# A change to a kernel

A Trainium2 kernel in raw Bass. Each change is traced through the code before it is run; then its result is given, and at the end why.

## The inputs

From the reference program:

~~~python
kernel_name = 'mk_conv_preact_d4_conv_nchw64_r2_c9aec5'
~~~

The reference program's inputs, by name, type and shape:

~~~text
x: float32 [4, 32, 96, 96]
L0_conv_w_qkv: float32 [96, 32]
L0_conv_rel_h: float32 [1, 14, 1, 4]
L0_conv_rel_w: float32 [1, 1, 14, 4]
L1_conv_W_ih: float32 [512, 32]
L1_conv_W_hh: float32 [512, 128]
L1_conv_b_ih: float32 [512]
L1_conv_b_hh: float32 [512]
L1_conv_W_lin: float32 [32, 128]
L1_conv_b_lin: float32 [32]
L2_conv_p_w: float32 [18, 32, 3, 3]
L2_conv_p_b: float32 [18]
L2_conv_m_w: float32 [9, 32, 3, 3]
L2_conv_m_b: float32 [9]
L2_conv_conv_w: float32 [32, 32, 3, 3]
L3_conv_M: float32 [8, 8]
~~~

## The kernel

This version passes the check below. Parts that the changes do not touch are left out, as marked.

~~~python
import itertools
from contextlib import ExitStack
import concourse.bass as bass
from concourse import mybir
F32 = mybir.dt.float32
BF16 = mybir.dt.bfloat16
I32 = mybir.dt.int32
U32 = mybir.dt.uint32
ALU = mybir.AluOpType
ACT = mybir.ActivationFunctionType
AX = mybir.AxisListType
P = 128
B, C, H, W = 4, 32, 96, 96
J = 4
R = H // J
HALO = 3
XR = R + 2 * HALO
GN_EPS = 1e-5
BLOCK = 8
WIN = BLOCK + 2 * HALO
HEADS = 4
D = C // HEADS
NB = 6
KEYS = WIN * WIN
HKEYS = KEYS // 2
HWIN = WIN // 2
QS = BLOCK * BLOCK
SCOLS = NB * BLOCK + 2 * HALO
NTERM = 6
ROWS = NTERM * 2 * D
NT = R // BLOCK
NG = 2 * NT
NU = NG * J
KR = 4
SLOTS = (3, 2, 2, 2)
PSLOTS = 4
K_TERMS = (slice(0, 3), slice(3, 5), slice(5, 6))
STORES = 6
HID = 128
CHUNKS = ((0, 8), (8, 24), (24, 48), (48, 96))
CHUNK = max(b - a for a, b in CHUNKS)
LIN = 8
GATE_OF = (1, 2, 0, 3)
BOTH_GATE_OF = (2, 0, 1, 3)
WARM = 4
HIST = 16
NTAP = 9
PADW = W + 2
NOFF = 2 * NTAP
NOUT = NOFF + NTAP
BLK = 32
NCOL = W // BLK
TROWS = R + 2
TABLE = TROWS * PADW * J
MROWS = 8
CH = MROWS * NCOL
OFFSET_ROWS = ((4, 8, 8, 4), (8, 8, 8), (8, 8, 8), (8, 8, 8))
CHUNK_OF = [(p, sum(rows[:m]), rows[m]) for p, rows in enumerate(OFFSET_ROWS) for m in range(len(rows))]
CHUNKS_UPTO = [sum(len(rows) for rows in OFFSET_ROWS[:p]) for p in range(B + 1)]
UNITS = R * NCOL
UNIT_AT = [(n, u) for n, (_, _, rows) in enumerate(CHUNK_OF) for u in range(rows * NCOL)]
GUNITS = NCOL
NGRP = UNITS // GUNITS
GN = GUNITS * BLK
ADDS = 2
NADD = NGRP // ADDS
SLOTS2 = 4
RING = 6
TURNS = [(r, r + 1) for r in range(1, R + 2, 2)] + [(0,)]
HIGH_ORDER = [i + 1 - 2 * (i % 2) for i in range(len(TURNS) - 2)] + [len(TURNS) - 2]
HIGH_AT = {i: n + 1 for n, i in enumerate(HIGH_ORDER)}
TSTORES = ((1, 4, 2, 2), (4, 9, 4, 6), (9, 17, 8, 10), (17, 24, 12, 12), (24, 26, 13, 13), (0, 1, 14, 13))
BS = 8
PAIR = 2 * BS
NPAIR = W // PAIR
FIRST = 4
HALVES = ((0, FIRST), (FIRST, NPAIR))
USES = ((("q", 0), ("o", 0), ("o", 1)), (("k", 0), ("k", 1)), (("v", 0), ("v", 1)), (("v", 2),))
def use_at(G, b, s):
    if s >= len(USES[b]):
        return None
    kind, i = USES[b][s]
    of = {"q": G + 2, "k": G + 2, "v": G + 1, "o": G - 1}[kind]
    return (kind, of, i) if 0 <= of < NG else None
def last_use(G, b, s):
    if s:
        return use_at(G, b, s - 1)
    return use_at(G, b - 1, 2) if b else None
def misc_order():
    order = []
# ... lines 91 to 95 left out
    for U in range(NU):
        for s in range(3):
            if s == 2 and U + 2 < NU:
                order.append(("max", U + 2, 0))
            if use_at(U // J, U % J, s):
                order.append(use_at(U // J, U % J, s))
    return order + [("o", NG - 1, 0), ("o", NG - 1, 1)]
MISC = misc_order()
NM = len(MISC)
MISC_NUMBER = {use: n for n, use in enumerate(MISC)}
def prep_points(p):
    return TABLE_POINTS + 2 * len(OFFSET_ROWS[p])
def due_parts():
    stages = [(6 + 3 * NU + W + prep_points(0), 0)]
    for p in range(1, B):
        stages += [(6 + 3 * NU, ATTENDED[p]), (W, STEPPED[p]), (prep_points(p), PREPARED[p])]
    stages += [(NT + 1, SHARED[0]), (NT + 1, SHARED[1]), (REST[0], SHARED[1] + REST[0]), (NT + 1, SHARED[2]),
               (REST[1] - FLUSH, B * UNITS), (FLUSH, B * UNITS)]
    due, done = [], 0
    for n, upto in stages:
        due += [PARTS * done + PARTS * (upto - done) * (i + 1) // n for i in range(n)]
        done = upto
    return due
def first_point(due, units):
    return next(i for i, n in enumerate(due) if n >= PARTS * units)
def convolution_points(due):
    convolve_at, add_at = [], []
    for k in range(B * NGRP):
        at = first_point(due, GUNITS * (k + 1)) + 2
        if k % ADDS == 0 and k:
            at = max(at, add_at[-1] + 1)
        convolve_at.append(at)
        if k % ADDS == ADDS - 1:
            add_at.append(at + 2)
    return convolve_at, add_at
PARTS = 3
TABLE_POINTS = 4
FLUSH = 8
ATTENDED = (0, 28, 95, 167)
STEPPED = (0, 59, 127, 199)
PREPARED = (0, 66, 138, 210)
SHARED = (213, 216, 230)
REST = (10, 58 + FLUSH)
DUE = due_parts()
CONVOLVE_AT, ADD_AT = convolution_points(DUE)
def network(nc, x_in, l0, l1, l2, l3, out):
# ... lines 142 to 145 left out
    tables = [nc.dram_tensor(f"sample_table{p}", [TABLE, 4 * C], F32, kind="Internal").ap() for p in range(B)]
    k_parts = nc.dram_tensor("k_parts", [2, P, NTERM, NB * KEYS], BF16, kind="Internal").ap()
    q_parts = nc.dram_tensor("q_parts", [2, P, NTERM, NB * 2 * QS], BF16, kind="Internal").ap()
    x_parts = nc.dram_tensor("x_parts", [P, 3, W, R], BF16, kind="Internal").ap()
    ctx = ExitStack()
    with ctx:
        def sb(name, shape, dt=F32, where=ctx):
            return where.enter_context(nc.sbuf_tensor(name, shape, dt))
        def sem(name):
            return ctx.enter_context(nc.semaphore(name))
# ... lines 156 to 194 left out
        with ExitStack() as a0:
            strip = sb("strip", [P, 2, WIN, SCOLS], where=a0)
            xwin = sb("xwin", [P, NB, KEYS], where=a0)
            k32 = sb("k32", [P, NB, KEYS], where=a0)
            kp = sb("kp", [P, 3, NB, KEYS], BF16, where=a0)
            q32 = sb("q32", [P, NB, 2, QS], where=a0)
            qp = sb("qp", [P, 3, NB, 2, QS], BF16, where=a0)
            kst = sb("kst", [P, KR, 2, NB, KEYS], BF16, where=a0)
            qst = sb("qst", [P, KR, 2, NB, 2, QS], BF16, where=a0)
            v = sb("v", [HKEYS, 2, NB * 2, J, HEADS, D + 1], where=a0)
            pt = sb("pt", [HKEYS, PSLOTS, 2, 2, 2 * QS], where=a0)
            mx = sb("mx", [P, 2, 2, NB], where=a0)
            mparts = sb("mparts", [2 * NB, 2, 2, P], BF16, where=a0)
# ... lines 208 to 212 left out
            part = sb("part", [P, 3, CHUNK, R], BF16, where=a1)
            sig = sb("sig", [HID, 3, W], where=a1)
            gc = sb("gc", [HID, 2, W], where=a1)
            prod = sb("prod", [HID, 2, W], where=a1)
            tcell = sb("tcell", [HID, W], where=a1)
            hist = sb("hist", [HID, HIST, W], where=a1)
            ones = sb("ones", [96, 2 * W], BF16, where=a1)
            whh = sb("whh", [HID, 4 * HID], where=a1)
            wlin = sb("wlin", [HID, C], where=a1)
        with ExitStack() as a2:
            near = sb("near", [P, TROWS + 1, PADW + 1], where=a2)
            tab = sb("tab", [PADW, TROWS, J, 4 * C], where=a2)
            base = sb("base", [P, UNITS, NOFF], where=a2)
            cw = sb("cw", [P, NTAP, J * BLK], where=a2)
            ot = sb("ot", [P, CH * BLK], where=a2)
            raw = sb("raw", [P, CH, BLK], where=a2)
            pos = sb("pos", [P, CH, NOFF], where=a2)
            posi = sb("posi", [P, CH, NOFF], I32, where=a2)
            flo = sb("flo", [P, CH, NOFF], where=a2)
            gt = sb("gt", [P, CH, NOFF], where=a2)
            frac = sb("frac", [P, CH, NOFF], where=a2)
            rest = sb("rest", [P, CH, NOFF], where=a2)
            mask = sb("mask", [P, CH, NTAP], where=a2)
            mx0 = sb("mx0", [P, CH, NTAP], where=a2)
            mx1 = sb("mx1", [P, CH, NTAP], where=a2)
        with ExitStack() as a3:
            xr = sb("xr", [P, 2, NPAIR, P], where=a3)
            xt = sb("xt", [P, 2, NPAIR, P], where=a3)
        bank0 = ctx.enter_context(nc.psum_tensor("bank0", [P, 512], F32))
        gates_all = ctx.enter_context(nc.psum_tensor("gates", [P, 2048], F32))
        last = [ctx.enter_context(nc.psum_tensor(f"bank{i}", [P, 512], F32)) for i in range(5, 8)]
        bank = [bank0[:, :]] + [gates_all[:, 512 * i:512 * (i + 1)] for i in range(4)] + [b[:, :] for b in last]
        out_ps = [bank[0][:, ADDS * GN * i:ADDS * GN * (i + 1)] for i in range(2)]
        mean_ps = bank[0][:, 2 * ADDS * GN:2 * ADDS * GN + 1]
        var_ps = bank[0][:, 2 * ADDS * GN + 1:2 * ADDS * GN + 2]
        s_ps = bank[1:3]
        st_ps = bank[3:6]
        pv_ps = bank[6]
        misc_ps = bank[7]
        last_ps = (bank[7], bank[1])
        gate = [bank[1 + n][:, 0:2 * W] for n in range(4)]
        warm_ps = bank[7][:, 0:2 * W]
        weight_ps = bank[5][:, 0:GUNITS * NTAP * 4]
        sum_ps = bank[5][:, GUNITS * NTAP * 4:GUNITS * NTAP * 4 + NTAP * C].rearrange("p (n c) -> p n c", c=C)
        lin_ps = [bank[5 if p == 0 else 7][:, 0:LIN * R] for p in range(B)]
        turn_ps = bank[1:5]
        off_ps = bank[6:8]
        t_ps = bank[1:3]
        o_ps = bank[3:5]
        x_loaded = [[sem(f"x_loaded{p}{i}") for i in range(3)] for p in range(B)]
        quart_in = sem("quart_in")
        consts_in = sem("consts_in")
        later_in = sem("later_in")
        temps_in = sem("temps_in")
        pool_step = sem("pool_step")
        weights_ready = sem("weights_ready")
        fills_set = sem("fills_set")
        pool_passed = sem("pool_passed")
        pv_zero = sem("pv_zero")
        stats_done = sem("stats_done")
        gn_aggr = sem("gn_aggr")
        gn_mean = sem("gn_mean")
        gn_step = sem("gn_step")
        gn_dev = sem("gn_dev")
        gn_var = sem("gn_var")
        gn_std = sem("gn_std")
        gn_ready = sem("gn_ready")
        edges_zero = sem("edges_zero")
        pads_mean = sem("pads_mean")
        ones_set = sem("ones_set")
        ones_in = sem("ones_in")
        strip_ready = sem("strip_ready")
        win_ready = sem("win_ready")
        misc_done = sem("misc_done")
        k32_ready = sem("k32_ready")
        k_cast = sem("k_cast")
        k_rest = sem("k_rest")
        k_split = sem("k_split")
        q32_ready = sem("q32_ready")
        q_cast = sem("q_cast")
        q_rest = sem("q_rest")
        q_split = sem("q_split")
        v_ready = sem("v_ready")
        parts_stored = [sem(f"parts_stored{i}") for i in range(2)]
# ... lines 297 to 363 left out
        MATH = 21
        FIRST_CONSTS = 7
        LATER_CONSTS = 7
        TEMPS = 6
        def wait(eng, s, value):
            if value > 0:
                eng.wait_ge(s, value)
        def windows_of(strip_rows):
            (part, parts), (row, rows), (col, _) = strip_rows.ap
            return bass.AP(strip_rows.tensor, strip_rows.offset, [[part, parts], [BLOCK * col, NB], [row, rows], [col, WIN]])
        def image(p):
            return x[:, p, HALO:HALO + R, :]
        block = ctx.enter_context(nc.Block())
        @block.sync
        def _(sp):
            def load_x(p):
                for i in range(3):
                    rows = slice((0, 11, 19)[i], (11, 19, XR)[i])
                    sp.dma_start(x[:, p, rows, :], x_in[p, :, rows, :]).then_inc(x_loaded[p][i], 16)
            def store_k(p, G, i):
                GG = NG * p + G
                sp.wait_ge(*((k_cast, 2 * GG + i + 1) if i < 2 else (k_split, GG + 1)))
                terms = K_TERMS[i]
                sp.dma_start(k_parts[G % 2, :, terms, :],
                             kp[:, i].rearrange("p b n -> p (b n)").unsqueeze(1).to_broadcast(
                                 [P, terms.stop - terms.start, NB * KEYS])).then_inc(parts_stored[G % 2], 16)
            def store_q(p, G):
                sp.wait_ge(q_split, NG * p + G + 1)
                for terms in K_TERMS:
                    sp.dma_start(q_parts[G % 2, :, terms, :],
                                 qp[:, 0:terms.stop - terms.start].rearrange("p i b s q -> p i (b s q)")).then_inc(parts_stored[G % 2], 16)
            def stacks_free(p, G):
                for j in range(KR):
                    wait(sp, stacked[j], 32 * (NG * p + G - 1))
            def load_stack(p, U):
                G, j = U // J, U % J
                sp.wait_ge(parts_stored[G % 2], 16 * STORES * (NG // 2 * p + G // 2 + 1))
                wait(sp, st_done, NB * (NU * p + U - KR + 1))
                for stack, parts in ((kst[0:ROWS, j].rearrange("p a k n -> p a (k n)"), k_parts),
                                     (qst[0:ROWS, j].rearrange("p a k s q -> p a (k s q)"), q_parts)):
                    sp.dma_start(stack, parts[G % 2, C * j:C * (j + 1)].rearrange("(g r) t n -> (r t) g n", r=2 * D)).then_inc(
                        stacked[j], 16)
            def place_maxima(p, U):
                sp.wait_ge(m_split, 2 * (NU * p + U + 1))
                for i in range(2):
                    sp.dma_start(qst[ROWS + i:ROWS + i + 1, U % KR], mparts[0:2 * NB, U % 2, i, :]).then_inc(m_placed[U % KR], 16)
# ... lines 410 to 436 left out
            def sequence_parts(p):
                sp.wait_ge(x_added, 2 * NG * (p + 1))
                for dst, src in ((whh[:, :], w_hh), (wlin[:, :], w_lin)):
                    sp.dma_start(dst, src).then_inc(steps_in, 16)
                for k, (first, last) in enumerate(CHUNKS):
                    n = len(CHUNKS) * p + k
                    sp.wait_ge(part_ready, n + 1)
                    sp.dma_start(x_parts[:, :, first:last, :], part[:, :, 0:last - first, :]).then_inc(parts_out, 16)
                    sp.wait_ge(parts_out, 16 * (n + 1))
                    for row, piece in enumerate((0, 1, 2, 0)):
                        sp.dma_start(xs[C * row:C * (row + 1), :, first:last, :].rearrange("c j t f -> c j (t f)"),
                                     x_parts[:, piece, first:last, :].rearrange("(j c) t f -> c j (t f)", j=J)).then_inc(xs_in[k], 16)
            def prepare(p):
                sp.wait_ge(lin_added, W // LIN * (p + 1))
                wait(sp, tab_stored, 16 * len(TSTORES) * p)
                sp.dma_start(base[:, :, :].rearrange("p u n -> p (u n)"), pix_base).then_inc(base_in, 16)
                sp.dma_start(cw[:, :, :].rearrange("p t o -> p (t o)"), conv_w).then_inc(taps_in, 16)
                sp.dma_start(x[C:P, p, HALO - 1, :], x[0:P - C, p, HALO + R - 1, :]).then_inc(halo_in, 16)
                sp.dma_start(x[0:P - C, p, HALO + R, :], x[C:P, p, HALO, :]).then_inc(halo_in, 16)
                rows_of = tables[p].rearrange("(s r j) k -> s r (j k)", s=PADW, j=J)
                for a, b, low, high in TSTORES:
                    sp.wait_ge(tab_low, len(TURNS) * p + low)
                    sp.wait_ge(tab_high, (len(TURNS) - 1) * p + high)
                    sp.dma_start(rows_of[:, a:b, :], tab[:, a:b].rearrange("s r j k -> s r (j k)")).then_inc(tab_stored, 16)
            def store_rows(p):
                for r in range(NT):
                    sp.wait_ge(row_added, 2 * (NT * p + r + 1))
                    sp.dma_start(out[p, :, BS * r:BS * (r + 1), :], image(p)[:, BS * r:BS * (r + 1), :]).then_inc(out_stored, 16)
# ... lines 465 to 482 left out
        def _(pool):
            n = 0
            def then(ins):
                nonlocal n
                ins.then_inc(pool_step, 1)
                n += 1
                pool.wait_ge(pool_step, n)
            pool.memset(eps[:, :], GN_EPS).then_inc(fills_set, 1)
            pool.wait_ge(temps_in, 16 * TEMPS)
            pool.wait_ge(q_split, 2)
            then(pool.tensor_copy(wb[:, :], wih))
            then(pool.tensor_tensor(wih, wih, wb[:, :], ALU.subtract))
            then(pool.tensor_copy(wa[0:96, :], wb[0:96, :]))
            then(pool.tensor_copy(wb[:, :], wih))
            then(pool.tensor_copy(wa[96:128, :], wb[96:128, :]))
            then(pool.tensor_tensor(wih, wih, wb[:, :], ALU.subtract))
            then(pool.tensor_copy(wb[0:32, :], wih[0:32, :]))
            then(pool.memset(wb[96:128, :], 0.0))
            then(pool.tensor_tensor(bias_a[0:96], bias_a[0:96], bias_b[0:96], ALU.add))
            then(pool.tensor_copy(bw[0:96, :], bias_a[0:96]))
            then(pool.tensor_tensor(bias_a[0:96], bias_a[0:96], bw[0:96, :], ALU.subtract))
            then(pool.tensor_copy(bw[32:64, :], bias_a[32:64]))
            then(pool.tensor_copy(bw[64:96, :], bias_a[64:96]))
            then(pool.tensor_tensor(bias_a[64:96], bias_a[64:96], bw[64:96, :], ALU.subtract))
            then(pool.tensor_copy(bw[64:96, :], bias_a[64:96]))
            then(pool.tensor_tensor(kron[:, :], ml, mr, ALU.mult))
# ... lines 509 to 525 left out
        def _(act):
# ... lines 527 to 533 left out
            def normalise():
                nonlocal gn_count
                act.wait_ge(gn_var, gn_count + 1)
                act.activation(std[:, :], var_ps, ACT.Sqrt, bias=eps[:, :]).then_inc(gn_std, 1)
                gn_count += 1
                act.wait_ge(gn_ready, gn_count)
            def attention(p):
                def windows(G):
                    act.wait_ge(strip_ready, NG * p + G + 1)
                    if G > 0:
                        act.wait_ge(misc_done, NM * p + MISC_NUMBER["v", G - 1, 2] + 1)
                    elif p > 0:
                        act.wait_ge(misc_done, NM * (p - 1) + MISC_NUMBER["v", NG - 1, 2] + 1)
                    act.activation(xwin[:, :, :].rearrange("p b (i j) -> p b i j", j=WIN), windows_of(strip[:, G % 2]),
                                   ACT.Copy).then_inc(win_ready, 1)
                def read_q(G):
                    GG = NG * p + G
                    act.wait_ge(misc_done, NM * p + MISC_NUMBER["q", G, 0] + 1)
                    wait(act, q_split, GG)
                    for slot in range(2):
                        act.activation(q32[:, :, slot, :].rearrange("p k (i j) -> p k i j", j=BLOCK),
                                       misc_ps[:, 0:NB * QS].rearrange("p (i k j) -> p k i j", k=NB, j=BLOCK),
                                       ACT.Copy, scale=hmask[:, slot:slot + 1]).then_inc(q32_ready, 1)
                def cast_q(G, i):
                    GG = NG * p + G
                    if i == 0:
                        wait(act, parts_stored[(GG - 1) % 2], 16 * STORES * ((GG - 1) // 2 + 1))
                        act.wait_ge(q32_ready, 2 * GG + 2)
                    else:
                        act.wait_ge(q_rest, GG + 1)
                    act.activation(qp[:, i], q32[:, :, :, :], ACT.Copy).then_inc(q_cast, 1)
                def cast_k(G, i):
                    GG = NG * p + G
                    if i == 0:
                        wait(act, parts_stored[(GG - 1) % 2], 16 * STORES * ((GG - 1) // 2 + 1))
                        act.wait_ge(k32_ready, 2 * GG + 2)
                    else:
                        act.wait_ge(k_rest, GG + 1)
                    act.activation(kp[:, i], k32[:, :, :], ACT.Copy).then_inc(k_cast, 1)
                def read_v(G, i):
                    act.wait_ge(misc_done, NM * p + MISC_NUMBER["v", G, i] + 1)
                    if NG * p + G >= 2:
                        act.wait_ge(pv_done, NB * (NU * p + J * (G - 1)))
                    act.activation(v[:, G % 2, 4 * i:4 * i + 4, :, :, 0:D].rearrange("p t b h d -> p t (b h) d"),
                                   misc_ps[0:HKEYS, :].rearrange("p (t m d) -> p t m d", t=4, d=D), ACT.Copy).then_inc(v_ready, 1)
                def read_o(G, i):
                    GG = NG * p + G
                    act.wait_ge(misc_done, NM * p + MISC_NUMBER["o", G, i] + 1)
                    wait(act, x_added, 2 * (GG - 1) + i + 1)
                    rows = last_ps[i] if G == NG - 1 else misc_ps
                    act.activation(sums_in[:, i].rearrange("p k n -> p (k n)"), rows[:, 0:NB * QS], ACT.Copy).then_inc(sums_in_done, 1)
                def exps(U, blk):
                    n = NB * (NU * p + U) + blk
                    act.wait_ge(st_done, n + 1)
                    wait(act, pv_done, n - PSLOTS + 1)
                    act.activation(pt[:, n % PSLOTS].rearrange("p a c n -> p (a c n)"), st_ps[n % SLOTS[p]][0:HKEYS, :],
                                   ACT.Exp).then_inc(exp_done, 1)
# ... lines 591 to 609 left out
                for U in range(NU):
                    G, b = U // J, U % J
                    for s in range(3):
                        exps(U, 2 * s)
                        exps(U, 2 * s + 1)
                        use = last_use(G, b, s)
                        if use and use[0] == "q":
                            read_q(use[1])
                        if use and use[0] == "o":
                            read_o(use[1], use[2])
                        if use and use[0] == "v":
                            read_v(use[1], use[2])
                        if (b, s) == (0, 0) and G + 1 < NG:
                            windows(G + 1)
# ... lines 624 to 634 left out
            def lstm(p):
                def cast_part(k, i):
                    n = len(CHUNKS) * p + k
                    T = CHUNKS[k][1] - CHUNKS[k][0]
                    if i == 0:
                        act.wait_ge(y_ready, n + 1)
                    else:
                        act.wait_ge(y_rest, n + 1)
                    act.activation(part[:, i, 0:T], xn[:, 0:T], ACT.Copy).then_inc(part_cast, 1)
# ... lines 644 to 649 left out
                for t in range(W):
                    tt = W * p + t
                    h, late = W * (t % 2), W * ((t + 1) % 2)
                    if p == 0:
# ... lines 654 to 660 left out
                        act.activation(sig[:, 2, :], gate[3][:, late:late + W], ACT.Sigmoid).then_inc(o_act, 1)
                    else:
                        act.wait_ge(g_done, tt + 1)
                        act.activation(gc[:, 0, :], gate[0][:, h:h + W], ACT.Tanh)
# ... lines 665 to 674 left out
            def prepare(p):
                def near_rows(a, b):
                    act.activation(near[:, a:b, 1:1 + W], x[:, p, HALO - 1 + a:HALO - 1 + b, :], ACT.Identity,
                                   bias=shift[:, p % 2, 2:3], scale=rstd[:, p % 2, 2:3]).then_inc(near_ready, 1)
                def low(i):
                    rows = [r for r in TURNS[i] if r < TROWS]
                    if i % 2 == 0 or i not in HIGH_AT:
                        act.wait_ge(tab_turned, len(TURNS) * p + i + 1)
                    else:
                        act.wait_ge(tab_high, (len(TURNS) - 1) * p + HIGH_AT[i])
                    act.activation(tab[:, rows[0]:rows[-1] + 1, :, 0:2 * C],
                                   turn_ps[i % 4][0:PADW, 0:2 * P * len(rows)].rearrange("p (r j k) -> p r j k", j=J, k=2 * C),
                                   ACT.Copy).then_inc(tab_low, 1)
                def offsets(n):
                    wait(act, raw_done, n)
                    cols = CHUNK_OF[n][2] * NCOL * BLK // 2
                    for half in range(2):
                        act.wait_ge(off_done, 2 * n + half + 1)
                        act.activation(ot[:, cols * half:cols * (half + 1)], off_ps[half][:, 0:cols], ACT.Identity,
                                       bias=obias[:, 0:1]).then_inc(off_out, 1)
                def masks(n):
                    N = CHUNK_OF[n][2] * NCOL
                    act.wait_ge(raw_done, n + 1)
                    wait(act, chain, MATH * n)
                    act.activation(mask[:, 0:N, :], raw[:, 0:N, NOFF:NOUT], ACT.Sigmoid).then_inc(mask_done, 1)
# ... lines 700 to 714 left out
                def normed(r):
                    n = NT * p + r
                    wait(act, row_turned, n - 1)
                    rows = x[:, p, HALO + BS * r:HALO + BS * (r + 1), :].rearrange("p h (c w) -> p c h w", w=PAIR)
                    act.activation(xr[:, r % 2].rearrange("p c (h w) -> p c h w", w=PAIR), rows, ACT.Identity,
                                   bias=shift[:, p % 2, 3:4], scale=rstd[:, p % 2, 3:4]).then_inc(row_normed, 1)
                def evacuate(r):
                    n = NT * p + r
                    act.wait_ge(row_turned, n + 1)
                    wait(act, row_multiplied, n - 1)
                    for i, (a, b) in enumerate(HALVES):
                        act.activation(xt[:, r % 2, a:b, :], t_ps[i][:, 0:P * (b - a)].rearrange("p (c n) -> p c n", n=P),
                                       ACT.Copy).then_inc(turned_out, 1)
# ... lines 728 to 740 left out
        def _(dve):
# ... lines 742 to 746 left out
            def combine(p, kind, records):
# ... lines 748 to 750 left out
                dve.wait_ge(stats_done, records_made)
                of = conv_stats[:, p, 0:6 * records] if kind == 3 else stats[:, par, kind, 0:6 * records]
                dve.bn_aggr(mv[:, :], of).then_inc(gn_aggr, 1)
                dve.wait_ge(gn_mean, i + 1)
                dve.tensor_copy(mean[:, par, kind:kind + 1], mean_ps).then_inc(gn_step, 1)
                dve.wait_ge(gn_step, 3 * i + 1)
                dve.tensor_tensor(dev[:, :], mv[:, 0:1], mean[:, par, kind:kind + 1], ALU.subtract).then_inc(gn_step, 1)
                dve.wait_ge(gn_step, 3 * i + 2)
                dve.scalar_tensor_tensor(out=var[:, :], in0=dev[:, :], scalar=dev[:, 0:1], in1=mv[:, 1:2],
# ... lines 760 to 767 left out
            def record(p, kind, k, pixels):
                nonlocal records_made
                to = conv_stats[:, p, 6 * k:6 * k + 6] if kind == 3 else stats[:, p % 2, kind, 6 * k:6 * k + 6]
                dve.bn_stats(to, pixels).then_inc(stats_done, 1)
                records_made += 1
            def weigh(uu):
                slot, (chunk, at) = uu % RING, UNIT_AT[uu]
                if uu % GUNITS == 0:
                    wait(dve, weighted, 2 * uu)
                    dve.tensor_copy(weight_ps, weight[:, chunk % SLOTS2, at:at + GUNITS].rearrange("p u n k -> p (u n k)")).then_inc(
                        weights_placed, 1)
                dve.wait_ge(gathered[slot], 16 * NTAP * (uu // RING + 1))
                dve.wait_ge(weights_placed, uu // GUNITS + 1)
                col = NTAP * 4 * (uu % GUNITS)
                w = weight_ps[:, col:col + NTAP * 4].rearrange("p (n k) -> p n k", k=4)
                corners = got[:, slot, :, 0:3 * C].rearrange("p n (k c) -> p n k c", c=C)
# ... lines 784 to 786 left out
            def add_corners(uu):
                slot = uu % RING
                dve.wait_ge(weighted, 2 * uu + 2)
                dve.tensor_tensor(sum_ps, sum_ps, got[:, slot, :, 2 * C:3 * C], ALU.add).then_inc(corners_added, 1)
                dve.wait_ge(corners_added, 2 * uu + 1)
                dve.tensor_tensor(sum_ps, sum_ps, got[:, slot, :, C:2 * C], ALU.add).then_inc(corners_added, 1)
            def turn(uu):
                k, i = uu // GUNITS, uu % GUNITS
                dve.wait_ge(corners_added, 2 * uu + 2)
                wait(dve, samp_turned, uu)
                dve.tensor_tensor(samp[:, :, :], sum_ps, got[:, uu % RING, :, 0:C], ALU.add).then_inc(reduced, 1)
                dve.wait_ge(reduced, uu + 1)
                if i == 0:
                    wait(dve, convolved, k - 1)
                dve.transpose(turned[:, k % 2, :, BLK * i:BLK * (i + 1)], samp[:, :, :]).then_inc(samp_turned, 1)
            def add_rows(n):
                p, k = n // NADD, n % NADD
                dve.wait_ge(convolved, ADDS * (n + 1))
                rows = image(p)[:, ADDS * k:ADDS * (k + 1), :].rearrange("p h w -> p (h w)")
                dve.tensor_tensor(rows, out_ps[n % 2], rows, ALU.add).then_inc(rows_added, 1)
                dve.wait_ge(rows_added, n + 1)
                record(p, 3, k, rows)
            def point():
                nonlocal point_count, parts_done, adds_done
                i = point_count
                point_count += 1
                while parts_done < DUE[i]:
                    if parts_done % PARTS == 0:
                        weigh(parts_done // PARTS)
                    elif parts_done % PARTS == 1:
                        add_corners(parts_done // PARTS)
                    else:
                        turn(parts_done // PARTS)
                    parts_done += 1
                while adds_done < B * NADD and ADD_AT[adds_done] <= i:
                    add_rows(adds_done)
                    adds_done += 1
            def points(n):
                for i in range(n):
                    point()
            def attention(p):
                def load_strip(G):
                    GG = NG * p + G
                    if GG >= 2:
                        of_p, of_G = (p, G - 2) if G >= 2 else (p - 1, NG + G - 2)
                        dve.wait_ge(win_ready, GG - 1)
                        dve.wait_ge(misc_done, NM * of_p + MISC_NUMBER["q", of_G, 0] + 1)
                        dve.wait_ge(misc_done, NM * of_p + MISC_NUMBER["k", of_G, 1] + 1)
                    to, of = (slice(HALO, SCOLS), slice(0, SCOLS - HALO)) if G % 2 == 0 else \
                             (slice(0, SCOLS - HALO), slice(W - (SCOLS - HALO), W))
                    t = G // 2
                    dve.tensor_scalar(strip[:, G % 2, :, to], x[:, p, BLOCK * t:BLOCK * t + WIN, of], rstd[:, p % 2, 0:1],
                                      shift[:, p % 2, 0:1], ALU.mult, ALU.add).then_inc(strip_ready, 1)
                def read_k(G, i):
                    GG = NG * p + G
                    dve.wait_ge(misc_done, NM * p + MISC_NUMBER["k", G, i] + 1)
                    if i == 0:
                        wait(dve, k_split, GG)
                    half = slice(HKEYS * i, HKEYS * (i + 1))
                    dve.tensor_tensor(k32[:, :, half].rearrange("p b (i j) -> p b i j", j=WIN),
                                      windows_of(misc_ps[:, 0:HWIN * SCOLS].rearrange("p (i j) -> p i j", j=SCOLS)),
                                      relb[:, half].rearrange("p (i j) -> p i j", j=WIN).unsqueeze(1).to_broadcast([P, NB, HWIN, WIN]),
                                      ALU.add).then_inc(k32_ready, 1)
                def rest_k(G):
                    GG = NG * p + G
                    dve.wait_ge(k_cast, 2 * GG + 1)
                    dve.tensor_tensor(k32[:, :, :], k32[:, :, :], kp[:, 0], ALU.subtract).then_inc(k_rest, 1)
                def split_k(G):
                    GG = NG * p + G
                    dve.wait_ge(k_cast, 2 * GG + 2)
                    dve.tensor_tensor(kp[:, 2], k32[:, :, :], kp[:, 1], ALU.subtract).then_inc(k_split, 1)
                def rest_q(G):
                    GG = NG * p + G
                    dve.wait_ge(q_cast, 2 * GG + 1)
                    dve.tensor_tensor(q32[:, :, :, :], q32[:, :, :, :], qp[:, 0], ALU.subtract).then_inc(q_rest, 1)
                def split_q(G):
                    GG = NG * p + G
                    dve.wait_ge(q_cast, 2 * GG + 2)
                    dve.tensor_tensor(qp[:, 2], q32[:, :, :, :], qp[:, 1], ALU.subtract).then_inc(q_split, 1)
                def row_max(U, j):
                    f = NB * (NU * p + U) + j
                    dve.wait_ge(s_filled, f + 1)
                    dve.tensor_reduce(mx[:, U % 2, j // 3, 2 * (j % 3):2 * (j % 3) + 2],
                                      s_ps[j % 2][:, 0:2 * KEYS].rearrange("p (k n) -> p k n", n=KEYS), AX.X, ALU.max).then_inc(s_read, 1)
                def split_max(U):
                    UU = NU * p + U
                    dve.wait_ge(misc_done, NM * p + MISC_NUMBER["max", U, 0] + 1)
                    if UU >= 2:
                        dve.wait_ge(m_placed[(U - 2) % KR], 32 * ((UU - 2) // KR + 1))
                    src = misc_ps[0:2 * NB, 0:P]
                    dve.tensor_scalar(mparts[:, U % 2, 0, :], src, -1.0, None, ALU.mult).then_inc(m_split, 1)
                    dve.wait_ge(m_split, 2 * UU + 1)
                    dve.scalar_tensor_tensor(out=mparts[:, U % 2, 1, :], in0=src, scalar=-1.0, in1=mparts[:, U % 2, 0, :],
                                             op0=ALU.mult, op1=ALU.subtract).then_inc(m_split, 1)
                def read_sums(U):
                    UU = NU * p + U
                    dve.wait_ge(pv_done, NB * (UU + 1))
                    if U >= J:
                        dve.wait_ge(misc_done, NM * p + MISC_NUMBER["o", U // J - 1, 1] + 1)
                    elif p > 0:
                        dve.wait_ge(misc_done, NM * (p - 1) + MISC_NUMBER["o", NG - 1, 1] + 1)
                    dve.tensor_copy(osb[:, U % J, :], pv_ps[:, 0:NB * QS]).then_inc(pv_read, 1)
                def add_attention(G, i):
                    n = 2 * (NG * p + G) + i
                    dve.wait_ge(sums_in_done, n + 1)
                    dve.reciprocal(sums_in[:, i, 1, :], sums_in[:, i, 1, :]).then_inc(recip_done, 1)
                    dve.wait_ge(recip_done, n + 1)
                    dve.tensor_tensor(sums_in[:, i, 0, :], sums_in[:, i, 0, :], sums_in[:, i, 1, :], ALU.mult).then_inc(quot_done, 1)
                    dve.wait_ge(quot_done, n + 1)
                    top = BLOCK * (G // 2)
                    rows = image(p)[:, top:top + BLOCK, NB * BLOCK * (G % 2):NB * BLOCK * (G % 2 + 1)].rearrange(
                        "p i (t b j) -> p t b i j", b=2, j=BLOCK)[:, :, i]
                    dve.tensor_tensor(rows, sums_in[:, i, 0, :].rearrange("p (t i j) -> p t i j", i=BLOCK, j=BLOCK), rows,
                                      ALU.add).then_inc(x_added, 1)
                    if G % 2 == 1 and i == 1:
                        dve.wait_ge(x_added, n + 1)
                        for k in range(2):
                            half = top + BLOCK // 2 * k
# ... lines 905 to 949 left out
                for U in range(NU):
                    G, b = U // J, U % J
                    for s in range(3):
                        use = last_use(G, b, s)
                        if use and use[0] == "k":
                            read_k(use[1], use[2])
                        ahead = U + 2 + s // 2
                        if ahead < NU:
# ... lines 958 to 981 left out
            def lstm(p):
                def columns(k):
                    first, last = CHUNKS[k]
                    n = len(CHUNKS) * p + k
                    if k >= 1:
                        dve.wait_ge(parts_out, 16 * n)
                    dve.tensor_scalar(xn[:, 0:last - first], image(p).rearrange("p f t -> p t f")[:, first:last, :],
                                      mean[:, p % 2, 1:2], rstd[:, p % 2, 1:2], ALU.subtract, ALU.mult).then_inc(y_ready, 1)
                def rest_part(k):
                    T = CHUNKS[k][1] - CHUNKS[k][0]
                    dve.wait_ge(part_cast, 2 * (len(CHUNKS) * p + k) + 1)
                    dve.tensor_tensor(xn[:, 0:T], xn[:, 0:T], part[:, 0, 0:T], ALU.subtract).then_inc(y_rest, 1)
                def last_part(k):
                    T = CHUNKS[k][1] - CHUNKS[k][0]
                    dve.wait_ge(part_cast, 2 * (len(CHUNKS) * p + k) + 2)
                    dve.tensor_tensor(part[:, 2, 0:T], xn[:, 0:T], part[:, 1, 0:T], ALU.subtract).then_inc(part_ready, 1)
                def add_linear(g):
                    n = W // LIN * p + g
                    dve.wait_ge(lin_done, n + 1)
                    cols = image(p)[:, :, LIN * g:LIN * (g + 1)]
                    dve.scalar_tensor_tensor(out=cols, in0=lin_ps[p].rearrange("p (t f) -> p f t", f=R), scalar=blin[:, 0:1],
                                             in1=cols, op0=ALU.add, op1=ALU.add).then_inc(lin_added, 1)
                    if g % 2 == 1:
                        dve.wait_ge(lin_added, n + 1)
                        k = g // 2
                        record(p, 2, k, image(p)[:, :, 2 * LIN * k:2 * LIN * (k + 1)])
# ... lines 1008 to 1017 left out
                for t in range(W):
                    tt = W * p + t
                    if p == 0:
# ... lines 1021 to 1025 left out
                        dve.wait_ge(prods_done, 2 * (tt + 1))
                    else:
                        dve.wait_ge(if_act, tt - W + 1)
                        dve.tensor_tensor(prod[:, :, :].rearrange("p k n -> p (k n)"), sig[:, 0:2].rearrange("p k n -> p (k n)"),
# ... lines 1030 to 1046 left out
            def prepare(p):
                def high(i):
                    rows = [r for r in TURNS[i] if r >= 1]
                    if i % 2 == 0:
                        dve.wait_ge(tab_low, len(TURNS) * p + i + 1)
                    else:
                        dve.wait_ge(tab_turned, len(TURNS) * p + i + 1)
                    dve.tensor_copy(tab[:, rows[0] - 1:rows[-1], :, 2 * C:4 * C],
                                    turn_ps[i % 4][0:PADW, 0:2 * P * len(rows)].rearrange("p (r j k) -> p r j k", j=J, k=2 * C)).then_inc(
                                        tab_high, 1)
# ... lines 1057 to 1073 left out
            def pixel_math(n):
                p, first, N = CHUNK_OF[n][0], NCOL * CHUNK_OF[n][1], NCOL * CHUNK_OF[n][2]
                k = n * MATH
                assert n < SLOTS2 or parts_done // PARTS >= sum(NCOL * rows for _, _, rows in CHUNK_OF[:n - SLOTS2 + 1])
                def then(ins):
                    nonlocal k
                    ins.then_inc(chain, 1)
                    k += 1
                    dve.wait_ge(chain, k)
# ... lines 1083 to 1095 left out
                then(dve.tensor_tensor(gt[:, 0:N, :], flo[:, 0:N, :], pos[:, 0:N, :], ALU.is_gt))
                then(dve.tensor_tensor(flo[:, 0:N, :], flo[:, 0:N, :], gt[:, 0:N, :], ALU.subtract))
                then(dve.tensor_tensor(frac[:, 0:N, :], pos[:, 0:N, :], flo[:, 0:N, :], ALU.subtract))
                then(dve.tensor_scalar(rest[:, 0:N, :], frac[:, 0:N, :], -1.0, 1.0, ALU.mult, ALU.add))
                then(dve.tensor_scalar(part_of, rows, float(R), None, ALU.is_ge))
# ... lines 1101 to 1116 left out
                def add(r):
                    n = NT * p + r
                    dve.wait_ge(row_multiplied, n + 1)
                    for i, (a, b) in enumerate(HALVES):
                        rows = image(p)[:, BS * r:BS * (r + 1), PAIR * a:PAIR * b].rearrange("p h (c w) -> p c h w", w=PAIR)
                        dve.wait_ge(row_normed, n + 1)
                        dve.tensor_tensor(rows, o_ps[i][:, 0:P * (b - a)].rearrange("p (c h w) -> p c h w", h=BS, w=PAIR), rows,
                                          ALU.add).then_inc(row_added, 1)
# ... lines 1125 to 1142 left out
        def _(pe):
# ... lines 1144 to 1146 left out
            def combine():
                nonlocal gn_count
                i = gn_count
                pe.wait_ge(gn_aggr, i + 1)
                pe.matmul(mean_ps, quart[:, :], mv[:, 0:1], start=True, stop=True).then_inc(gn_mean, 1)
                pe.wait_ge(gn_dev, i + 1)
                pe.matmul(var_ps, quart[:, :], var[:, :], start=True, stop=True).then_inc(gn_var, 1)
                gn_count += 1
            def convolve(k):
                n = k // ADDS
                pe.wait_ge(samp_turned, GUNITS * (k + 1))
                if k % ADDS == 0:
                    wait(pe, rows_added, n)
                at = GN * (k % ADDS)
                for tap in range(NTAP):
                    mm = pe.matmul(out_ps[n % 2][:, at:at + GN], wout[:, tap, :], turned[:, k % 2, tap, :], start=(tap == 0), stop=(tap == NTAP - 1))
                mm.then_inc(convolved, 1)
            def point():
                nonlocal point_count, groups_done
                i = point_count
                point_count += 1
                while groups_done < B * NGRP and CONVOLVE_AT[groups_done] <= i:
                    convolve(groups_done)
                    groups_done += 1
            def points(n):
                for i in range(n):
                    point()
            def attention(p):
# ... lines 1175 to 1189 left out
                def out_rows(to, i, columns):
                    N = BLOCK * NB * BLOCK // 2
                    for k in range(2):
                        for slot in range(2):
                            for j in columns:
                                mm = pe.matmul(to[C * j:C * (j + 1), N * k:N * (k + 1)], hrows[:, i, k, slot, :],
                                               osb[:, j, :].rearrange("p (t s q) -> p s t q", s=2, q=QS)[:, slot],
                                               start=(slot == 0), stop=(slot == 1))
                    return mm
                def project(kind, G, i):
                    GG = NG * p + G
# ... lines 1201 to 1220 left out
                def maxima(U):
                    misc_free(MISC_NUMBER["max", U, 0])
                    pe.wait_ge(s_read, NB * (NU * p + U + 1))
                    pe.transpose(misc_ps[0:2 * NB, 0:P], mx[:, U % 2].rearrange("p a k -> p (a k)"), ident[:, :]).then_inc(misc_done, 1)
                def fill(U, j):
                    UU = NU * p + U
                    if j == 0:
                        pe.wait_ge(stacked[U % KR], 32 * (UU // KR + 1))
                    f = NB * UU + j
                    wait(pe, s_read, f - 1)
                    for k in range(2):
                        blk = 2 * (j % 3) + k
                        mm = pe.matmul(s_ps[j % 2][:, KEYS * k:KEYS * (k + 1)],
                                       qst[0:ROWS, U % KR, j // 3, blk].rearrange("p s q -> p (s q)"),
                                       kst[0:ROWS, U % KR, j // 3, blk, :], start=True, stop=True)
                    mm.then_inc(s_filled, 1)
                def turned_scores(U, blk):
                    UU = NU * p + U
# ... lines 1239 to 1249 left out
                def sums(U, s):
                    UU = NU * p + U
# ... lines 1252 to 1336 left out
                def both_recurrence(t):
                    pe.wait_ge(hid_done, W * p + t)
                    h = W * (t % 2)
                    for n, g in enumerate(BOTH_GATE_OF):
                        mm = pe.matmul(gate[n][:, h:h + W], whh[:, HID * g:HID * (g + 1)], hist[:, (t - 1) % HIST, :], start=False, stop=True,
                                       skip_group_check=True)
                        if n != 1:
                            mm.then_inc((g_done, None, if_done, o_done)[n], 1)
# ... lines 1345 to 1358 left out
                def inputs_ahead(t):
                    if t + 1 == W:
                        return
                    if t % 2 == 1:
                        pe.wait_ge(g_act, W * p + t + 1)
                        inputs(t + 1, t + 3, (0, 1))
                    else:
                        pe.wait_ge(o_act, W * p + t + 1)
                        inputs(t + 1, min(t + 3, W), (2, 3))
                def recurrence(t):
                    pe.wait_ge(hid_done, W * p + t)
                    for n in range(4):
                        h = W * ((t + n // 2) % 2)
                        pe.matmul(gate[n][:, h:h + W], whh[:, HID * GATE_OF[n]:HID * (GATE_OF[n] + 1)], hist[:, (t - 1) % HIST, :],
                                  start=False, stop=True, skip_group_check=True).then_inc((f_done, g_done, i_done, o_done)[n], 1)
                def keep_warm():
                    for i in range(WARM):
                        pe.matmul(warm_ps, wa[:, HID * (i % 4):HID * (i % 4 + 1)], xs[:, :, 0:2, :].rearrange("p j t f -> p t j f"),
                                  start=True, stop=True)
                def linear(g):
                    wait(pe, lin_added, W // LIN * p + g)
                    at = LIN * g % HIST
                    for j in range(J):
                        mm = pe.matmul(lin_ps[p][C * j:C * (j + 1), :], wlin[:, :], hist[:, at:at + LIN, R * j:R * (j + 1)], start=True, stop=True)
                    mm.then_inc(lin_done, 1)
# ... lines 1384 to 1413 left out
            def prepare(p):
                def turn(i):
                    pe.wait_ge(near_ready, 5 * p + min(i // 4 + 1, 3) if i < 12 else 5 * p + i - 8)
                    if i >= 4:
                        pe.wait_ge(tab_low, len(TURNS) * p + i - 3)
                        pe.wait_ge(tab_high, (len(TURNS) - 1) * p + HIGH_AT[i - 4])
                    for n, r in enumerate(TURNS[i]):
                        dst = turn_ps[i % 4][0:PADW, 2 * P * n:2 * P * (n + 1)].rearrange("p (j s c) -> p s j c", j=J, c=C)
                        for s in range(2):
                            mm = pe.transpose(dst[:, s], near[:, r, s:s + PADW], ident[:, :])
                    mm.then_inc(tab_turned, 1)
                def offsets(n):
                    _, first, rows = CHUNK_OF[n]
                    if first == 0:
                        pe.wait_ge(taps_in, 16 * (p + 1))
                    for half in range(2):
                        wait(pe, off_out, 2 * (n - 1) + half + 1)
                        for tap in range(NTAP):
                            top = first + rows // 2 * half + tap // 3
                            mm = pe.matmul(off_ps[half][:, 0:rows // 2 * W], cw[:, tap, :],
                                           near[:, top:top + rows // 2, tap % 3:tap % 3 + W], start=(tap == 0), stop=(tap == NTAP - 1))
                        mm.then_inc(off_done, 1)
                        point()
# ... lines 1437 to 1447 left out
                def turn(r):
                    n = NT * p + r
                    pe.wait_ge(row_normed, n + 1)
                    wait(pe, turned_out, 2 * n)
                    for c in range(NPAIR):
                        i = c // FIRST
                        mm = pe.transpose(t_ps[i][:, P * (c - FIRST * i):P * (c - FIRST * i + 1)], xr[:, r % 2, c, :], ident[:, :])
                    mm.then_inc(row_turned, 1)
                def multiply(r):
                    n = NT * p + r
                    pe.wait_ge(turned_out, 2 * n + 2)
                    wait(pe, row_added, 2 * n)
                    for c in range(NPAIR):
                        i = c // FIRST
                        mm = pe.matmul(o_ps[i][:, P * (c - FIRST * i):P * (c - FIRST * i + 1)], xt[:, r % 2, c, :], kron[:, :],
                                       start=True, stop=True)
                    mm.then_inc(row_multiplied, 1)
# ... lines 1465 to 1486 left out
def kernel(**inputs):
# ... lines 1488 to 1493 left out
    def put(name, array):
        array = np.ascontiguousarray(array)
        arrays[name] = array
        return nc.dram_tensor(name, array.shape, mybir.dt.from_np(array.dtype), kind="ExternalInput").ap()
    def diagonal(w):
        w = np.asarray(w)
        full = np.zeros((J, C) + w.shape[1:-1] + (J, w.shape[-1]), np.float32)
        for j in range(J):
            full[j, :, ..., j, :] = w
        return full.reshape(P, -1)
# ... lines 1504 to 1516 left out
    ones_rows = nc.dram_tensor("ones_rows", [2, KR * 2 * NB * KEYS], BF16, kind="ExternalInput").ap()
    arrays["ones_rows"] = np.ones((2, KR * 2 * NB * KEYS), mybir.dt.np(BF16))
    l0 = [put("w_q", diagonal(w_qkv[0:C].T)), put("w_k", diagonal(w_qkv[C:2 * C].T)), put("w_v", diagonal(w_qkv[2 * C:3 * C].T)),
          put("rel", np.tile(rel, (P // D, 1))), put("head_mask", head_mask),
          put("head_rows", head_rows.reshape(P, 8 * C)), ones_rows]
    def bias_rows(b):
        rows = np.zeros((96, 4 * HID), np.float32)
        rows[0] = rows[32] = rows[64] = b
        return rows
    l1 = [put("w_ih", np.tile(a["L1_conv_W_ih"].T, (4, 1))), put("w_hh", a["L1_conv_W_hh"].T),
          put("b_ih", bias_rows(a["L1_conv_b_ih"])), put("b_hh", bias_rows(a["L1_conv_b_hh"])),
          put("w_lin", a["L1_conv_W_lin"].T), put("b_lin", np.tile(a["L1_conv_b_lin"], J)[:, None])]
# ... lines 1529 to 1547 left out
    out = nc.dram_tensor("out", [B, P, R, W], F32, kind="ExternalOutput").ap()
# ... lines 1549 to 1552 left out
~~~

## The check

Each version is built for the chip and then run in the instruction-level simulator with its race detector on. The run must end, and the outputs must be finite and agree with the reference within bounds. A version can fail by a data race, a semaphore race, a deadlock, NaN or inf, wrong values, a read of memory that it has not written, or a refusal by the build. The simulator fills memory that was never written with NaN and refuses most reads of bytes that still belong to an earlier tile.

## Change 1, to the kernel above

~~~diff
--- before.py
+++ after.py
@@ -249,6 +249,7 @@
         st_ps = bank[3:6]
         pv_ps = bank[6]
         misc_ps = bank[7]
+        pause_ps = bank[6][:, NB * QS:NB * QS + 4 * NB * 5].rearrange("p (u b n) -> p u b n", u=4, b=NB)
         last_ps = (bank[7], bank[1])
         gate = [bank[1 + n][:, 0:2 * W] for n in range(4)]
         warm_ps = bank[7][:, 0:2 * W]
@@ -847,22 +848,42 @@
                                       windows_of(misc_ps[:, 0:HWIN * SCOLS].rearrange("p (i j) -> p i j", j=SCOLS)),
                                       relb[:, half].rearrange("p (i j) -> p i j", j=WIN).unsqueeze(1).to_broadcast([P, NB, HWIN, WIN]),
                                       ALU.add).then_inc(k32_ready, 1)
+                def pieces(p, n):
+                    return (slice(0, n),) if p == 0 else [slice(i, i + 1) for i in range(n)]
+                def pause(use, b):
+                    dve.memset(pause_ps[:, use, b.start], 0.0)
                 def rest_k(G):
                     GG = NG * p + G
                     dve.wait_ge(k_cast, 2 * GG + 1)
-                    dve.tensor_tensor(k32[:, :, :], k32[:, :, :], kp[:, 0], ALU.subtract).then_inc(k_rest, 1)
+                    for b in pieces(p, NB):
+                        if b.start:
+                            pause(0, b)
+                        ins = dve.tensor_tensor(k32[:, b, :], k32[:, b, :], kp[:, 0, b], ALU.subtract)
+                    ins.then_inc(k_rest, 1)
                 def split_k(G):
                     GG = NG * p + G
                     dve.wait_ge(k_cast, 2 * GG + 2)
-                    dve.tensor_tensor(kp[:, 2], k32[:, :, :], kp[:, 1], ALU.subtract).then_inc(k_split, 1)
+                    for b in pieces(p, NB):
+                        if b.start:
+                            pause(1, b)
+                        ins = dve.tensor_tensor(kp[:, 2, b], k32[:, b, :], kp[:, 1, b], ALU.subtract)
+                    ins.then_inc(k_split, 1)
                 def rest_q(G):
                     GG = NG * p + G
                     dve.wait_ge(q_cast, 2 * GG + 1)
-                    dve.tensor_tensor(q32[:, :, :, :], q32[:, :, :, :], qp[:, 0], ALU.subtract).then_inc(q_rest, 1)
+                    for b in pieces(p, NB):
+                        if b.start:
+                            pause(2, b)
+                        ins = dve.tensor_tensor(q32[:, b, :, :], q32[:, b, :, :], qp[:, 0, b], ALU.subtract)
+                    ins.then_inc(q_rest, 1)
                 def split_q(G):
                     GG = NG * p + G
                     dve.wait_ge(q_cast, 2 * GG + 2)
-                    dve.tensor_tensor(qp[:, 2], q32[:, :, :, :], qp[:, 1], ALU.subtract).then_inc(q_split, 1)
+                    for b in pieces(p, NB):
+                        if b.start:
+                            pause(3, b)
+                        ins = dve.tensor_tensor(qp[:, 2, b], q32[:, b, :, :], qp[:, 1, b], ALU.subtract)
+                    ins.then_inc(q_split, 1)
                 def row_max(U, j):
                     f = NB * (NU * p + U) + j
                     dve.wait_ge(s_filled, f + 1)
~~~

### Trace

1. The hunks in order.
- Hunk 1 adds `pause_ps`, a view of `bank[6]`, columns `NB * QS` = 384 to 384 + 4·6·5 = 504, shaped [128, 4, 6, 5].
- Hunk 2 adds `pieces(p, n)` and `pause(use, b)`, the latter a VectorE memset of `pause_ps[:, use, b.start]` with no increment and no wait.
- `rest_k`, `split_k`, `rest_q` and `split_q` loop over pieces, with a pause before every piece but the first. They touch `k32`, `kp`, `q32`, `qp`, and one increment each of `k_rest`, `k_split`, `q_rest`, `q_split`.

2. Does `pause_ps` fit and is the memset legal? A bank is 512 fp32 columns, and 504 is inside it. The rearrange of 120 columns into (4, 6, 5) is exact. `b.start` runs 1 to 5 and `use` 0 to 3, so each memset writes [128, 5] fp32. VectorE may write 4-byte dtypes to PSUM. The operand is legal.

3. Are the pieces right? For `p == 0`, `pieces` gives `slice(0, 6)`, `b.start` is 0, there is no pause, and the one instruction covers what the old one did. For p = 1 the list is `slice(0,1)` … `slice(5,6)`. First trip: `k32[:, 0:1, :]` is [128, 1, 196] and `kp[:, 0, 0:1]` is [128, 1, 196]. Middle trip b = 3 takes row 3; the last takes row 5. For q, `q32[:, 5:6, :, :]` and `qp[:, 0, 5:6]` are both [128, 1, 2, 64]. All six blocks are covered once and the shapes match.

4. Are the counts unchanged? `ins.then_inc(k_rest, 1)` sits after the loop, so each call still raises its semaphore by one. `cast_k` with i = 1 waits `k_rest, GG + 1`; `store_k` with i = 2 waits `k_split, GG + 1`; both still match. The q waits `q_rest, GG + 1` and `q_split, NG * p + G + 1` match too.

5. Does the last piece's increment cover the earlier pieces? ACT reads all of `k32` after `k_rest`. The Trainium skill describes the VectorE queue as strict FIFO, and the increment is attached to the last engine instruction of that queue. Earlier pieces go through the same pipe before it. The pieces write disjoint rows and none reads another's output, so there is no read-after-write among them. No deadlock or wrong value arises here.

6. Can the pauses overwrite a value somebody reads? `pv_ps[:, 0:NB * QS]` in `read_sums` ends at column 384, where `pause_ps` begins. `off_ps = bank[6:8]` is read by `ot` at `off_ps[half][:, 0:cols]`, with cols at most 8·3·32/2 = 384. The pause bytes overlap neither reader. VectorE writes also leave the accumulation bits alone. So finite wrong results by byte overlap are not indicated in these lines.

7. Two pauses on the same columns belong to different G, for instance `rest_k(1)` and `rest_k(2)`. Between them lie the later `tensor_tensor` with `k_rest` and the ACT casts that wait on it, then `dve.wait_ge(k_cast, …)` before the next use. The same-engine rewrite is ordered through that chain.

8. Who else touches bank 6 during attention? `pv_ps = bank[6]` is the destination of TensorE's sums, as `pv_done` and `read_sums` show. The body of `sums` is left out and is not guessed at. What is visible: DVE waits `pv_done, NB * (UU + 1)`, copies `pv_ps`, and raises `pv_read`. Thus a unit's six blocks accumulate in bank 6 on TensorE over that unit, handed over whole to DVE by one pair of semaphores.

9. Is the pause inside that handover? `rest_k` waits only on `k_cast, 2 * GG + 1`. That count comes from ACT's `cast_k` with i = 0, which waits on `parts_stored` and on `k32_ready`. None of those is a statement that TensorE has left bank 6. Likewise `rest_q` and the splits wait only on `q_cast` or `k_cast`.

10. Could an earlier DVE wait supply the order? Take p = 1 and U = 4, after `read_sums` of some unit u. That read needs `pv_done` = 6·(12·4·0 + …) counted in blocks; its exact index is not needed. It raises `pv_read`, which releases the bank to the next unit's matmuls. A pause issued after that `read_sums` runs while TensorE may be writing the next unit's `pv_ps`. A pause issued before it has not yet waited for the six `pv_done` of the unit in flight. With units' sums in flight and no wait added, for a pause to be safe it would have to lie between the `pv_done` wait and the `pv_read` increment, and `read_sums` has only its own copy (and another wait) there.

11. Step 10's product is loose: NT = 24/8 = 3, NG = 6, NU = 24, so p = 1 starts at UU = 24, `pv_done` 144. For its unit U = 4, `read_sums` waits for 6·29 = 174. The conclusion about the window stands.

12. Does ACT pacing close it? `exps` raises `exp_done` and waits `pv_done, n - PSLOTS + 1`, so up to four blocks of `pt` are ready ahead of TensorE's sums. ACT's order of casts and exps therefore does not prove the sums finished before a cast. No visible edge runs from the pause to TensorE either: the next sums do not wait on `k_rest`.

13. Do disjoint columns excuse it? The Trainium skill's PSUM page says a TensorE write and a VectorE write in the same bank and 32-partition quadrant at once collide, a different address included. The pause spans all 128 partitions, so it shares every quadrant the sums write. The existing allocation respects this: `SLOTS = (3, 2, 2, 2)` drops `bank[5]` from the scores for p > 0, where `weight_ps` and `sum_ps` live. The pauses run precisely for p > 0 in a bank TensorE still uses.

14. Remaining places: `split_k`, `rest_q` and `split_q` repeat the same exposure; five pauses per call, four calls per G, six G and three images give 360 pauses. The p = 0 image is unaffected. The call sites are left out, but no printed wait in the four helpers guards bank 6.

15. Weighing: arithmetic, shapes, counts and bounds hold. The fault met first would be an unordered VectorE memset into bank 6 against TensorE's `pv_ps` matmuls, in image 1's attention or its prefetch. The forecast is a data race of the PSUM bank kind; the remaining doubt is the unprinted part of the schedule.

Verdict before the run: it fails with a data race (chance of passing: 14 in 100).

### Result

The version failed with a data race.

~~~text
PsumBankConflict: PSUM bank conflict (core 0): DVE WRITE(bank6) and the earlier PE WRITE(bank6) both use PSUM bank 6, partitions 0-31, and nothing orders them: the earlier instruction is PE instruction #3771 and engine DVE is only synchronized with PE instructions through #3758.
Prior Instruction I-32758 :  PE Matmult out=[dt.float32@bank6_set+128:[[512, 18], [1, 128]]] in=[dt.float32@pt_set+128:[[2048, 98], [1, 128]], dt.float32@v_set+756:[[3456, 98], [1, 18]]] start_tensor_calc=False stop_tensor_calc=True tile_size=(128, 32) tile_position=(0, 0) 
Current Instruction I-18124 : DVE Memset out=[dt.float32@bank6_set+449:[[512, 128], [1, 5]]] mode=Const constant=0 
~~~

## Trying a fix

Steps 8 to 13 found this fault. Offset 449 is 384 + 2·30 + 5: the first pause of `rest_q`. PE #3771 is a `pt`/`v` matmul into bank 6; DVE knows PE only through #3758. Bank 5, DVE's own during later attentions, needs no new wait.

~~~diff
--- before.py
+++ after.py
@@ -250,5 +250,6 @@
         pv_ps = bank[6]
         misc_ps = bank[7]
-        pause_ps = bank[6][:, NB * QS:NB * QS + 4 * NB * 5].rearrange("p (u b n) -> p u b n", u=4, b=NB)
+        pause_at = GUNITS * NTAP * 4 + NTAP * C
+        pause_ps = bank[5][:, pause_at:pause_at + 4 * NB * 4].rearrange("p (u b n) -> p u b n", u=4, b=NB)
         last_ps = (bank[7], bank[1])
         gate = [bank[1 + n][:, 0:2 * W] for n in range(4)]
~~~

For p > 0, the printed users of bank 5 are DVE's `weight_ps` and `sum_ps`, ending at column 108 + 288 = 396. Four columns per pause end at 492; five would reach 516. Image 0's scores and linear sums in bank 5 should be finished before image 1's attention. All four helpers share the view, so all pauses move. The left-out schedule and the pieces without increments remain the risk, a modest one. Chance of passing: 88 in 100.

The patched version passed the check.

The pass bears out that moving the filler writes out of the bank that takes the attention sums cures the fault, with no wait added. All four helpers keep their pauses; the patch gives up one of five columns per pause. The claims that image 0's use of bank 5 is over by image 1's attention, and that DVE has the bank afterwards, rested partly on left-out lines. The patched version was not run on a chip.

## Why change 1 failed

The rule is from the Trainium skill's PSUM page: two engines must not touch one bank and quadrant unordered, disjoint columns included. Before the change, the four helpers wrote only SBUF, so their waits on ACT counts were enough. For p > 0, `SLOTS` of 2 and `lin_ps` in bank 7 leave the printed uses of bank 5 to DVE.

On a chip, accesses that coincide would raise `PSUM_COLLISION`, status 1004, as that page measured for TensorE against VectorE writes even at disjoint columns (one host).

The trace in hindsight. Steps 9 and 13 decided it: the helpers wait only on ACT counts, and distinct columns of one bank still collide.

Step 12 is false in "No visible edge runs from the pause to TensorE either". `k_rest` leads through `cast_k`, `k_cast`, `store_k`, `parts_stored` and `load_stack` to `stacked`, on which PE's `fill` waits. That orders only later PE work and does not cover sums in flight.

Its claim "the next sums do not wait on `k_rest`" rested on the left-out `sums`, as did step 10's account of bank release. The result settles the doubt left over the unprinted schedule: at that memset DVE was not ordered behind the matmul.

To carry over. When a filler write is placed in spare columns of a PSUM bank, check every engine that uses that bank and quadrant at that time, and look for a wait ordering them; unused columns are not enough.
